# Score phase: the Vector engine's step semaphores and their thresholds reworked

A Trainium2 kernel in raw Bass, reviewed for correctness before it was run.

## The reference

~~~python
import numpy as np
import jax
import jax.numpy as jnp
def _softmax(x, axis=-1):
    return jax.nn.softmax(x, axis=axis)
def _gelu(x):
    return jax.nn.gelu(x, approximate=True)
def _silu(x):
    return jax.nn.silu(x)
def _sigmoid(x):
    return jax.nn.sigmoid(x)
def _layernorm(x, axis=-1, eps=1e-05):
    m = jnp.mean(x, axis=axis, keepdims=True)
    v = jnp.var(x, axis=axis, keepdims=True)
    return (x - m) / jnp.sqrt(v + eps)
def _scatter_add(tgt, idx, src, axis=0):
    return tgt.at[idx].add(src)
def _segment_sum(src, seg, n):
    return jax.ops.segment_sum(src, seg, n)
kernel_name = 'mk_gnn_resnorm_d1_gnn_r8_e66906'
def setup_inputs(seed: int=0):
    np.random.seed(seed)
    _w = jnp.asarray
    def _rec_inputs():
        import jax
        import jax.numpy as jnp
        _gk = jax.random.key(seed)
        x = -6.415e-05 + 1 * jax.random.normal(jax.random.fold_in(_gk, 1), (2500, 512), jnp.float32)
        src = jax.random.randint(jax.random.fold_in(_gk, 2), (40000,), 0, 2500, jnp.int32)
        dst = jax.random.randint(jax.random.fold_in(_gk, 3), (40000,), 0, 2500, jnp.int32)
        _o = jnp.argsort(dst, stable=True)
        src = src[_o]
        dst = dst[_o]
        edge_type_10 = jax.random.randint(jax.random.fold_in(_gk, 12), (40000,), 0, 10, jnp.int32)
        edge_weight = 0.000747931 + 0.998196 * jax.random.normal(jax.random.fold_in(_gk, 13), (40000,), jnp.float32)
        return (x, src, dst, edge_type_10, edge_weight)
    x, src, dst, edge_type_10, edge_weight = _rec_inputs()
    def _L0_gnn_setup():
        import jax, jax.numpy as jnp
        import numpy as np
        N, E, H, D, C, L = (2500, 40000, 8, 64, 512, 2)
        def layer_norm(x, g, b, eps=1e-05):
            mu = x.mean(-1, keepdims=True)
            var = ((x - mu) ** 2).mean(-1, keepdims=True)
            return (x - mu) / jnp.sqrt(var + eps) * g + b
        key = jax.random.key(seed)
        ks = jax.random.split(key, 14)
        s = 0.02
        x = jax.random.normal(ks[0], (N, C), jnp.float32)
        edge_index = jax.random.randint(ks[1], (2, E), 0, N, jnp.int32)
        edge_type = jax.random.randint(ks[2], (E,), 0, 10, jnp.int32)
        edge_repre = jax.random.normal(ks[3], (E,), jnp.float32)
        Wq = jax.random.normal(ks[4], (L, C, C), jnp.float32) * s
        Wk = jax.random.normal(ks[5], (L, C, C), jnp.float32) * s
        Wv = jax.random.normal(ks[6], (L, C, C), jnp.float32) * s
        Ws = jax.random.normal(ks[7], (L, C, C), jnp.float32) * s
        bq = jnp.zeros((L, C), jnp.float32)
        bk = jnp.zeros((L, C), jnp.float32)
        bv = jnp.zeros((L, C), jnp.float32)
        bs = jnp.zeros((L, C), jnp.float32)
        W1 = jax.random.normal(ks[8], (C, 2 * C), jnp.float32) * s
        b1 = jnp.zeros((2 * C,), jnp.float32)
        W2 = jax.random.normal(ks[9], (2 * C, C), jnp.float32) * s
        b2 = jnp.zeros((C,), jnp.float32)
        ln_g = jnp.ones((C,), jnp.float32)
        ln_b = jnp.zeros((C,), jnp.float32)
        return {'x': x, 'edge_index': edge_index, 'edge_type': edge_type, 'edge_repre': edge_repre, 'Wq': Wq, 'bq': bq, 'Wk': Wk, 'bk': bk, 'Wv': Wv, 'bv': bv, 'Ws': Ws, 'bs': bs, 'W1': W1, 'b1': b1, 'W2': W2, 'b2': b2, 'ln_g': ln_g, 'ln_b': ln_b}
    _L0_gnn_all = _L0_gnn_setup()
    _L0_gnn_in = {k: v for k, v in _L0_gnn_all.items() if k in ('Wq', 'bq', 'Wk', 'bk', 'Wv', 'bv', 'Ws', 'bs', 'W1', 'b1', 'W2', 'b2', 'ln_g', 'ln_b')}
    del _L0_gnn_all
    return {'x': x, 'src': src, 'dst': dst, 'edge_type_10': edge_type_10, 'edge_weight': edge_weight, 'L0_gnn_Wq': _L0_gnn_in['Wq'], 'L0_gnn_bq': _L0_gnn_in['bq'], 'L0_gnn_Wk': _L0_gnn_in['Wk'], 'L0_gnn_bk': _L0_gnn_in['bk'], 'L0_gnn_Wv': _L0_gnn_in['Wv'], 'L0_gnn_bv': _L0_gnn_in['bv'], 'L0_gnn_Ws': _L0_gnn_in['Ws'], 'L0_gnn_bs': _L0_gnn_in['bs'], 'L0_gnn_W1': _L0_gnn_in['W1'], 'L0_gnn_b1': _L0_gnn_in['b1'], 'L0_gnn_W2': _L0_gnn_in['W2'], 'L0_gnn_b2': _L0_gnn_in['b2'], 'L0_gnn_ln_g': _L0_gnn_in['ln_g'], 'L0_gnn_ln_b': _L0_gnn_in['ln_b']}
def reference(x, src, dst, edge_type_10, edge_weight, L0_gnn_Wq, L0_gnn_bq, L0_gnn_Wk, L0_gnn_bk, L0_gnn_Wv, L0_gnn_bv, L0_gnn_Ws, L0_gnn_bs, L0_gnn_W1, L0_gnn_b1, L0_gnn_W2, L0_gnn_b2, L0_gnn_ln_g, L0_gnn_ln_b):
    import jax
    import jax.numpy as jnp
    def _L0_gnn_ref(x, edge_index, edge_type, edge_repre, Wq, bq, Wk, bk, Wv, bv, Ws, bs, W1, b1, W2, b2, ln_g, ln_b):
        import jax, jax.numpy as jnp
        import numpy as np
        N, E, H, D, C, L = (2500, 40000, 8, 64, 512, 2)
        def layer_norm(x, g, b, eps=1e-05):
            mu = x.mean(-1, keepdims=True)
            var = ((x - mu) ** 2).mean(-1, keepdims=True)
            return (x - mu) / jnp.sqrt(var + eps) * g + b
        src, dst = (edge_index[0], edge_index[1])
        enc = x
        scale = 1.0 / jnp.sqrt(jnp.float32(D))
        for l in range(L):
            q = (x @ Wq[l] + bq[l]).reshape(N, H, D)
            k = (x @ Wk[l] + bk[l]).reshape(N, H, D)
            v = (x @ Wv[l] + bv[l]).reshape(N, H, D)
            a = (q[dst] * k[src]).sum(-1) * scale
            amax = jax.ops.segment_max(a, dst, num_segments=N)
            amax = jnp.where(jnp.isfinite(amax), amax, 0.0)
            e = jnp.exp(a - amax[dst])
            denom = jax.ops.segment_sum(e, dst, num_segments=N)
            alpha = e / (denom[dst] + 1e-16)
            agg = jax.ops.segment_sum(alpha[:, :, None] * v[src], dst, num_segments=N).reshape(N, C)
            x = agg + (x @ Ws[l] + bs[l]) + enc
        x = layer_norm(x, ln_g, ln_b)
        x = jax.nn.relu(x @ W1 + b1) @ W2 + b2 + x
        x = layer_norm(x, ln_g, ln_b)
        return x + enc
    edge_index = jnp.stack([src, dst])
    x = _layernorm(x + _L0_gnn_ref(x, edge_index, edge_type_10, edge_weight, L0_gnn_Wq, L0_gnn_bq, L0_gnn_Wk, L0_gnn_bk, L0_gnn_Wv, L0_gnn_bv, L0_gnn_Ws, L0_gnn_bs, L0_gnn_W1, L0_gnn_b1, L0_gnn_W2, L0_gnn_b2, L0_gnn_ln_g, L0_gnn_ln_b), axis=-1)
    return x
_drawn_inputs = setup_inputs
def setup_inputs(seed=0):
    import zlib
    import numpy as np
    out = dict(_drawn_inputs(seed))
    spreads = {'L0_gnn_bq': (0.0, 0.8),
     'L0_gnn_bk': (0.0, 0.8),
     'L0_gnn_bv': (0.0, 0.1),
     'L0_gnn_bs': (0.0, 0.1),
     'L0_gnn_b1': (0.0, 0.542),
     'L0_gnn_b2': (0.0, 0.1),
     'L0_gnn_ln_g': (1.0, 0.2),
     'L0_gnn_ln_b': (0.0, 0.1)}
    factors = {'L0_gnn_Wq': 5.039, 'L0_gnn_Wk': 4.929}
    for name, (base, spread) in spreads.items():
        noise = np.random.default_rng([zlib.crc32(name.encode()), seed]).standard_normal(out[name].shape)
        drawn = base * np.exp(spread * noise) if base else spread * noise
        out[name] = jnp.asarray(drawn.astype(out[name].dtype))
    for name, factor in factors.items():
        out[name] = (out[name] * factor).astype(out[name].dtype)
    return out
~~~

## The kernel before

This version passed the check below.

Parts that the change does not touch are left out, as marked.

~~~python
import concourse.bass as bass
from concourse import mybir
from contextlib import ExitStack
F32 = mybir.dt.float32
F32R = mybir.dt.float32r
U8 = mybir.dt.uint8
I32 = mybir.dt.int32
ALU = mybir.AluOpType
ACT = mybir.ActivationFunctionType
AX = mybir.AxisListType
P = 128
NODES, EDGES, C, HEADS, LAYERS = 2500, 40000, 512, 8, 2
HID = 2 * C
D = C // HEADS
KC = C // P
FC = HID // P
BLOCKS = -(-NODES // P)
ROWS = BLOCKS * P
TPS = 2
SE = TPS * P
EDGE_ROWS = -(-EDGES // SE)
STEPS = EDGE_ROWS + BLOCKS - 1
TILES = STEPS * TPS
STEP_GROUPS = 2
TABLE = STEP_GROUPS * P
CHUNKS = P // HEADS
CT = TILES // CHUNKS
SLOTS = CT * P
HALF = 8
BODY = 2 * HALF
LISTED = STEPS + HALF
RING, V_RING = HALF, BODY
PRODS = 2
EVS, SUMS = 4, 2
HOT_STEPS, HOTS = 2, 4
PAIR = HOT_STEPS * SE
AGG = C + HEADS
DVE_HEADS1, DVE_HEADS2 = 6, 5
XS = 4
LOCALS = 4
BIASES = 4
KEY_BIAS = slice(96, 98)
NONE = 255
OUTS = 3
SIDE = 3 * KC + 1
PER_STEP = -(-OUTS * SIDE // HALF)
BIG = 1e30
PAD_DST = 1 << 20
EPS = 1e-5
assert STEPS % BODY == 0 and TILES % CHUNKS == 0 and STEPS + HALF <= TABLE
Q_BY = 6
# ... lines 52 to 54 left out
class Phase:
    def __init__(self, nc, stack, tag):
        self.nc, self.stack, self.tag, self.sems = nc, stack, tag, []
    def sb(self, name, shape, dt=F32):
        return self.stack.enter_context(self.nc.sbuf_tensor(f"{self.tag}_{name}", shape, dt))
    def ps(self, name, shape):
        return self.stack.enter_context(self.nc.psum_tensor(f"{self.tag}_{name}", shape, F32))
    def sem(self, name):
        self.sems.append(self.nc.alloc_semaphore(f"{self.tag}_{name}"))
# ... lines 64 to 74 left out
def eight_values(nc, engine, row, n, largest):
    return nc.values_load_multi_w_load_instructions(
        row[0:1, bass.ds(n, HALF)], engines=[engine], min_val=0, max_val=largest,
        skip_runtime_bounds_check_because="made on the chip as the number of a block, below BLOCKS for every step")[1]
def build_constants(nc, k):
    with ExitStack() as stack:
# ... lines 81 to 84 left out
        with nc.Block() as block:
# ... lines 86 to 90 left out
            def _(dve):
# ... lines 92 to 96 left out
                link(nc.vector.tensor_copy(k.iota_col[:], col_i[:]))
                link(nc.vector.tensor_scalar(k.ident[:], k.iota_row[:], k.iota_col[:, 0:1], None, ALU.is_equal))
def split_product(nc, out, a_hi, a_lo, b_hi, b_lo, chunks, begins=True, ends=True):
    n = 3 * len(chunks)
# ... lines 101 to 106 left out
def first_keys(nc, k):
    with ExitStack() as stack:
        ph = Phase(nc, stack, "keys0")
        KS = 4
# ... lines 111 to 127 left out
        first_row, stop_row, n_steps, steps_end, steps_start, passed, rank, order = (
            ph.sb(n, [P, BLOCKS]) for n in ("first_row", "stop_row", "n_steps", "steps_end", "steps_start", "passed", "rank", "order"))
        before, steps_before = ph.sb("before", [P, BLOCKS, BLOCKS]), ph.sb("steps_before", [P, BLOCKS, BLOCKS])
        step_no = ph.sb("step_no", [P, STEP_GROUPS])
        begun, active = ph.sb("begun", [P, STEP_GROUPS, BLOCKS]), ph.sb("active", [P, STEP_GROUPS, BLOCKS])
# ... lines 133 to 148 left out
        QUART = 512 // P
        QUARTS = -(-CT // QUART)
# ... lines 151 to 155 left out
        k_raw_in = [ph.sem("k_raw_in0"), ph.sem("k_raw_in1")]
        raw_in = [None] + [ph.sem(f"raw_in{i}") for i in range(1, len(matrices))]
        k_hi, k_lo, w_hi, w_lo = (ph.sem(n) for n in ("k_hi", "k_lo", "w_hi", "w_lo"))
        bias_in, rows_in, rows_hi, rows_split, rows_put = (ph.sem(n) for n in ("bias_in", "rows_in", "rows_hi", "rows_split", "rows_put"))
# ... lines 160 to 169 left out
        TABLES_AT, KEYS_AT, ENDS_AT = 11, 13, 16
# ... lines 171 to 176 left out
        with nc.Block() as block:
# ... lines 178 to 220 left out
            def _(pool):
# ... lines 222 to 224 left out
                for g in range(STEP_GROUPS):
                    at = bass.IndirectOffsetOnAxis(ap=row_i[:, g:g + 1], axis=0)
                    nc.gpsimd.indirect_dma_start(src_i[:, g, :], None, k.src, at).then_inc(src_in, 16)
                    nc.gpsimd.indirect_dma_start(sdst_i[:, g, :], None,
                                                 k.dst.rearrange("(r e) -> r e", e=SE), at).then_inc(sdst_in, 16)
                pool.wait_ge(src_in, 16 * STEP_GROUPS)
# ... lines 231 to 349 left out
            def _(dve):
# ... lines 351 to 375 left out
                def sizes():
                    dve.wait_ge(summed, 1)
                    link(v.tensor_copy(start[:], small[:, 0:BLOCKS + 1]))
                    link(v.tensor_copy(start_i[:], start[:]))
                    link(v.tensor_scalar(start_i[:], start_i[:], SE.bit_length() - 1, None, ALU.logical_shift_right))
                    link(v.tensor_copy(first_row[:], start_i[:, 0:BLOCKS]))
                    link(v.tensor_scalar(stop_row[:], start[:, 1:], float(SE - 1), None, ALU.add))
                    link(v.tensor_copy(start_i[:, 0:BLOCKS], stop_row[:]))
                    link(v.tensor_scalar(start_i[:], start_i[:], SE.bit_length() - 1, None, ALU.logical_shift_right))
                    link(v.tensor_copy(stop_row[:], start_i[:, 0:BLOCKS]))
                    link(v.tensor_tensor(n_steps[:], stop_row[:], first_row[:], ALU.subtract))
                    link(v.tensor_tensor(passed[:], start[:, 1:], start[:, 0:BLOCKS], ALU.is_gt))
                    link(v.tensor_tensor(n_steps[:], n_steps[:], passed[:], ALU.mult))
                def ranks():
                    link(v.scalar_tensor_tensor(rank[:], n_steps[:], float(P), numbers, ALU.mult, ALU.subtract))
                    link(v.tensor_tensor(before[:], rank[:].unsqueeze(1).to_broadcast([P, BLOCKS, BLOCKS]),
                                         rank[:].unsqueeze(2).to_broadcast([P, BLOCKS, BLOCKS]), ALU.is_gt))
                    link(v.tensor_tensor(steps_before[:], before[:], n_steps[:].unsqueeze(1).to_broadcast([P, BLOCKS, BLOCKS]),
                                         ALU.mult))
                    link(v.tensor_reduce(steps_start[:], steps_before[:], AX.X, ALU.add))
                    link(v.tensor_tensor(steps_end[:], steps_start[:], n_steps[:], ALU.add))
                def blocks_of_steps():
                    v.tensor_copy(of_block[:, 0, :], numbers)
                    v.tensor_reduce(of_block[:, 1, :], before[:], AX.X, ALU.add)
                    v.tensor_tensor(of_block[:, 2, :], first_row[:], steps_start[:], ALU.subtract)
                    link(v.tensor_scalar(of_block[:, 3, :], numbers, float(P), float(-BLOCKS * P), ALU.mult, ALU.add))
                    for g in range(STEP_GROUPS):
                        last = v.tensor_scalar(step_no[:, g:g + 1], k.iota_col[:], float(g * P), None, ALU.add)
                    link(last)
                    by_group = lambda a: a[:].unsqueeze(1).to_broadcast([P, STEP_GROUPS, BLOCKS])
# ... lines 406 to 409 left out
                def rows_of_steps():
# ... lines 411 to 414 left out
                    link(v.tensor_reduce(of_step[:].rearrange("p g i -> p (g i)"),
                                         picked[:].rearrange("p g i b -> p (g i) b"), AX.X, ALU.add))
                    link(v.tensor_tensor(row_no[:], of_step[:, :, 2], step_no[:], ALU.add))
                    link(v.tensor_scalar(row_no[:], row_no[:], float(EDGE_ROWS - 1), 0.0, ALU.min, ALU.max))
                    v.tensor_copy(row_i[:], row_no[:]).then_inc(rows_known, 1)
                    v.tensor_scalar(block_lo[:], of_step[:, :, 3], float(BLOCKS * P), None, ALU.add).then_inc(lo_known, 1)
                def order_of_blocks():
                    places = of_block[:, 1, :].unsqueeze(1).to_broadcast([P, BLOCKS, BLOCKS])
                    link(v.tensor_tensor(before[:], places, numbers.unsqueeze(2).to_broadcast([P, BLOCKS, BLOCKS]), ALU.is_equal))
                    link(v.tensor_tensor(before[:], before[:], numbers.unsqueeze(1).to_broadcast([P, BLOCKS, BLOCKS]), ALU.mult))
                    link(v.tensor_reduce(order[:], before[:], AX.X, ALU.add))
                    v.tensor_copy(k.order_row[:], order[0:1, :])
                def own_edges():
                    dve.wait_ge(edges_cast, 1)
                    dve.wait_ge(lo_known, 1)
                    for g in range(STEP_GROUPS):
                        last = v.tensor_scalar(local[:, g, :], sdst_f[:, g, :], block_lo[:, g:g + 1], None, ALU.subtract)
                    link(last)
                    link(v.tensor_scalar(inside[:], local[:], 0.0, None, ALU.is_ge))
                    link(v.scalar_tensor_tensor(inside[:], local[:], float(P), inside[:], ALU.is_lt, ALU.mult))
                def only_own(out, of, none):
                    link(v.scalar_tensor_tensor(out[:], of[:], float(-none), inside[:], ALU.add, ALU.mult))
                    return v.tensor_scalar(out[:], out[:], float(none), None, ALU.add)
                def local_numbers():
                    link(only_own(local, local, NONE))
# ... lines 440 to 459 left out
                def scale_starts():
                    v.tensor_scalar(fresh[:, 1:SLOTS], fresh[:, 1:SLOTS], -BIG, None, ALU.mult).then_inc(fresh_known, 1)
                def link_chunks():
                    dve.wait_ge(ends_turned, 1)
# ... lines 464 to 527 left out
def gather_rows(nc, k, pool, table, rows, sources, index, held, first_index, wait_index, asked, arrived, rows_used):
# ... lines 529 to 533 left out
    pool.wait_ge(first_index, 1)
    def gather_half(half, turn, times):
        wait_index(half, turn, times)
        for s in range(HALF):
            for used in rows_used:
                pool.wait_ge(used, HALF * half + s + 1)
            pool.sem_inc(asked, 1)
            slot = (HALF * turn + s) % ring
            for t in range(TPS):
                at = bass.IndirectOffsetOnAxis(ap=index[:, turn, s * TPS + t:s * TPS + t + 1], axis=0)
                nc.gpsimd.indirect_dma_start(rows[:, slot, t, :], None, table, at).then_inc(arrived[slot], 16)
    with pool.Fori(0, halves // turns) as it:
        for turn in range(turns):
# ... lines 547 to 549 left out
def score(nc, k, layer):
    with ExitStack() as stack:
        ph = Phase(nc, stack, f"score{layer}")
        spare = [0]
        def in_work(n):
            spare[0] += n
            return k.work[:, spare[0] - n:spare[0]]
        rows = in_work(RING * TPS * C).rearrange("p (r t n) -> p r t n", t=TPS, n=C)
        prod = in_work(PRODS * TPS * C).rearrange("p (r t n) -> p r t n", t=TPS, n=C)
        index = in_work(2 * HALF * TPS).bitcast(I32).rearrange("p (q n) -> p q n", q=2)
        tally = in_work(2 * HALF * TPS * (HEADS - DVE_HEADS1)).rearrange("p (u t h) -> p u t h", u=2, h=HEADS - DVE_HEADS1)
        later = layer > 0
        if later:
            with ExitStack() as early:
                early.enter_context(nc.sbuf_tensor("score_pad", [P, BLOCKS * 2 * C - 2 * KC * C], F32))
                w_raw = early.enter_context(nc.sbuf_tensor("score_w_raw", [P, 2, KC, C], F32))
        q = ph.sb("q", [P, BLOCKS * 2 * C], F32R)
        hot = ph.sb("hot", [P, 2, PAIR], F32R)
        local = ph.sb("local", [P, LOCALS, PAIR], U8)
        v_out, skip = ph.sb("v_out", [P, C]), ph.sb("skip", [P, C])
        xt = ph.sb("xt", [P, 2, 2, KC, P], F32R)
        q_ps = [ph.ps(f"q_ps{i}", [P, TPS, C]) for i in range(2)]
        new_q, new_v, new_skip = (ph.ps(n, [P, C]) for n in ("new_q", "new_v", "new_skip"))
        q_at = lambda b, part: q[:, bass.ds(b * (2 * C) + part * C, C)]
        gathered_before = layer * STEPS // RING
        first_index, index_ready = ph.sem("first_index"), ph.sem("index_ready")
        asked = ph.sem("asked")
        local_in = [ph.sem(f"local_in{i}") for i in range(LOCALS)]
        squared, hot_ready, q_ready = ph.sem("squared"), ph.sem("hot_ready"), ph.sem("q_ready")
        multiplied, act_summed, dve_summed = ph.sem("multiplied"), ph.sem("act_summed"), ph.sem("dve_summed")
        xt_in = [ph.sem("xt_in0"), ph.sem("xt_in1")]
        base_in = ph.sem("base_in")
        q_product, q_high, q_split = ph.sem("q_product"), ph.sem("q_high"), ph.sem("q_split")
        v_product, v_done, v_stored = ph.sem("v_product"), ph.sem("v_done"), ph.sem("v_stored")
        skip_product, skip_done, skip_stored = ph.sem("skip_product"), ph.sem("skip_done"), ph.sem("skip_stored")
        if later:
            w_raw_in = [ph.sem("w_raw_in0"), ph.sem("w_raw_in1")]
            w_hi, w_lo = ph.sem("w_hi"), ph.sem("w_lo")
            matrices, split_at = (k.Wv, k.Ws), (k.w_v, k.w_skip)
        LOOPS = STEPS // BODY
        FULL = (BLOCKS - 1) // 2
        PAIRS = HALF // HOT_STEPS
        assert FULL * 2 + 1 == BLOCKS - 1 and LOOPS == FULL + 2
        with nc.Block() as block:
            @block.gpsimd
            def _(pool):
                gather_rows(nc, k, pool, k.k_d, rows, k.src_t[:].rearrange("p s t -> p (s t)"), index, 1, first_index,
                            lambda half, turn, times: pool.wait_ge(index_ready, half + 1), asked, k.k_in, [multiplied])
            @block.sync
            def _(sp):
                def load_local(pair, slot):
                    sp.dma_start(local[:, slot, :], k.local_d[bass.ds(sp.snap(pair * PAIR), PAIR)].partition_broadcast(P)
                                 ).then_inc(local_in[slot], 16)
                def first_node(place):
                    return sp.snap(sp.value_load(k.order_row[0:1, bass.ds(place, 1)], min_val=0, max_val=BLOCKS - 1) * P)
                def load_xt(node, u):
                    sp.dma_start(xt[:, u].rearrange("p a c n -> p (a c n)").bitcast(F32), k.xt_d[bass.ds(node, P), :]
# ... lines 607 to 617 left out
                def run_half(half, q, skip_before, place, next_place, now_base):
                    locals_of(half, (0,))
                    if skip_before is not None:
                        store_skip(half, skip_before)
                    locals_of(half, (1,))
                    if now_base:
                        node = first_node(place)
                        sp.wait_ge(skip_stored, 16 * half)
                        load_base(node)
                    if next_place is not None:
                        node = first_node(next_place)
                        sp.wait_ge(skip_product, half)
                        load_xt(node, q)
                    locals_of(half, (2, 3))
                    if place is not None:
                        node = first_node(place)
                        sp.wait_ge(v_done, half + 2)
# ... lines 635 to 647 left out
                load_base(first_node(1))
                locals_of(0, (0, 1))
                node = first_node(2)
                sp.wait_ge(q_product, 1)
                load_xt(node, 0)
                locals_of(0, (2, 3))
                node = first_node(1)
                sp.wait_ge(v_done, 2)
                sp.dma_start(k.v_d[bass.ds(node, P), :], v_out[:]).then_inc(v_stored, 16)
                run_half(1, 1, 1, 2, 3, True)
                with sp.Fori(1, FULL) as it:
                    for q in range(2):
                        half = 2 * it + q
                        run_half(half, q, half, half + 1, half + 2, True)
                h = 2 * FULL
                run_half(h, 0, h, h + 1, 0, True)
                run_half(h + 1, 1, h + 1, 0, None, True)
                locals_of(h + 2, (0,))
                store_skip(h + 2, 0)
                locals_of(h + 2, (1, 2, 3))
                sp.wait_ge(v_stored, 16 * (BLOCKS + 1))
                sp.wait_ge(skip_stored, 16 * BLOCKS)
            @block.tensor
            def _(pe):
                pe.sem_inc(q_ready, 1)
                def product(item, u, half):
                    which, i = item // SIDE, item % SIDE
                    c, n = (KC, 0) if i == SIDE - 1 else (i // 3, i % 3)
                    out, w, done = ((new_q, k.wq, q_product), (new_v, k.w_v, v_product), (new_skip, k.w_skip, skip_product))[which]
                    if i == 0:
                        if which == 0:
                            pe.wait_ge(q_split, half + 1)
                        elif which == 1:
                            pe.wait_ge(v_done, half + 1)
                        else:
                            pe.wait_ge(skip_done, half + 1)
                        if later and which > 0:
                            pe.wait_ge(w_lo, which)
                    at = slice(32 * which, 32 * which + 2)
                    ins = side_product(nc, out[:], xt[:, u], w, k.bias[at, :], k.ones[at, :].bitcast(F32R), c, n)
                    if i == SIDE - 1:
                        ins.then_inc(done, 1)
                def body(it, sides):
                    for h in range(2):
                        half = 2 * it + h
                        u = 1 - h
                        items = {"all": range(OUTS * SIDE), "rest": range(SIDE, OUTS * SIDE), None: ()}[sides[h]]
                        places = eight_values(nc, mybir.EngineType.PE, k.place_row, HALF * half, BLOCKS - 1)
                        for s in range(HALF):
# ... lines 697 to 700 left out
                            if s == Q_BY and sides[h] == "all":
                                pe.wait_ge(q_split, half + 2)
                            pe.wait_ge(multiplied, n + RING - 1)
                            parts = q[:, bass.ds(place * (2 * C), 2 * C)]
                            for t in range(TPS):
                                e = (s % HOT_STEPS * TPS + t) * P
                                for part in range(2):
                                    last = nc.tensor.matmul(q_ps[s % 2][:, t, :], hot[:, s // HOT_STEPS % 2, e:e + P],
                                                            parts[:, part * C:(part + 1) * C], start=part == 0, stop=part == 1)
                            last.then_inc(q_ready, 1)
                            for i in range(s * PER_STEP, (s + 1) * PER_STEP):
                                if i < len(items):
                                    if i == 0:
                                        pe.wait_ge(xt_in[u], 16 * (it + h + 1))
                                    product(items[i], u, half)
                pe.wait_ge(xt_in[0], 16)
                for i in range(SIDE):
                    c, n = (KC, 0) if i == SIDE - 1 else (i // 3, i % 3)
                    last = side_product(nc, new_q[:], xt[:, 0], k.wq, k.bias[0:2, :], k.ones[0:2, :].bitcast(F32R), c, n)
                last.then_inc(q_product, 1)
                pe.wait_ge(q_split, 1)
                with pe.Fori(0, FULL) as it:
                    body(it, ("all", "all"))
                body(FULL, ("all", "rest"))
                body(FULL + 1, (None, None))
            @block.vector
            def _(dve):
                def multiply(n, s, times):
                    dve.wait_ge(k.k_in[s % RING], 16 * TPS * (gathered_before + times))
                    dve.wait_ge(q_ready, n + 2)
                    dve.wait_ge(act_summed, n + 1)
                    dve.wait_ge(dve_summed, n + 1)
                    nc.vector.tensor_tensor(prod[:, s % PRODS], q_ps[s % 2][:], rows[:, s % RING], ALU.mult
                                            ).then_inc(multiplied, 1)
                def add_up(n, s, heads):
                    dve.wait_ge(multiplied, n + RING + 1)
                    nc.vector.tensor_reduce(
                        k.edge[:, bass.ds(n * TPS, TPS), 0:heads],
                        prod[:, s % PRODS, :, 0:heads * D].rearrange("p t (h d) -> p t h d", d=D), AX.X, ALU.add
                    ).then_inc(dve_summed, 1)
                def q_low(place):
                    dve.wait_ge(q_high, place + 1)
                    nc.vector.tensor_tensor(q_at(place, 1), new_q[:], q_at(place, 0).bitcast(F32), ALU.subtract
                                            ).then_inc(q_split, 1)
                def take_skip(half):
                    dve.wait_ge(skip_product, half)
                    dve.wait_ge(base_in, 16 * half)
                    nc.vector.tensor_tensor(skip[:], new_skip[:], skip[:], ALU.add).then_inc(skip_done, 1)
                sources = k.src_t[:].rearrange("p s t -> p (s t)")
                dve.sem_inc(index_ready, 1)
                dve.sem_inc(multiplied, RING)
                dve.sem_inc(dve_summed, PRODS)
                dve.sem_inc(v_stored, 16)
                dve.sem_inc(v_done, 1)
                dve.sem_inc(skip_done, 1)
                def weight_low(i):
                    dve.wait_ge(w_hi, i + 1)
                    nc.vector.tensor_tensor(split_at[i][1][:], w_raw[:, i], split_at[i][0][:].bitcast(F32), ALU.subtract
                                            ).then_inc(w_lo, 1)
                def body(it, sides, heads, last, weights=False):
                    for h in range(2):
                        half = 2 * it + h
                        n = BODY * it + HALF * h
                        ends = last and h == 1
                        for s in range(HALF):
                            multiply(n + s, s, half + 1)
                            if s == 0 and not ends:
                                nc.vector.tensor_copy(index[:, 1 - h, :], sources[:, bass.ds((half + 1) * HALF * TPS, HALF * TPS)]
                                                      ).then_inc(index_ready, 1)
                            if s > 0:
                                add_up(n + s - 1, s - 1, heads)
                            if weights and h == 0 and s == 1:
                                weight_low(1)
                            if s == 1 and sides[h][0]:
                                take_skip(half)
                            if s == 4 and sides[h][1]:
                                q_low(half + 1)
                        add_up(n + HALF - 1, HALF - 1, heads)
                q_low(0)
                if later:
                    weight_low(0)
                body(0, ((False, True), (True, True)), DVE_HEADS1, False, later)
                with dve.Fori(1, FULL) as it:
                    body(it, ((True, True), (True, True)), DVE_HEADS1, False)
                body(FULL, ((True, True), (True, False)), DVE_HEADS1, False)
                body(FULL + 1, ((True, False), (False, False)), DVE_HEADS1, True)
            @block.scalar
            def _(act):
                def q_hi(place):
                    act.wait_ge(q_product, place + 1)
                    nc.scalar.activation(q_at(place, 0), new_q[:], ACT.Copy).then_inc(q_high, 1)
                def take_v(half):
                    act.wait_ge(v_product, half + 1)
                    act.wait_ge(v_stored, 16 * (half + 1))
                    nc.scalar.activation(v_out[:], new_v[:], ACT.Copy).then_inc(v_done, 1)
                def keep(half, h, heads):
                    act.wait_ge(act_summed, HALF * half + (HALF + PRODS))
                    nc.scalar.copy(k.edge[:, bass.ds(half * (HALF * TPS), HALF * TPS), heads:HEADS],
                                   tally[:, h, :, 0:HEADS - heads])
                def one_hot(pair, part, slot, times):
                    act.wait_ge(local_in[part], 16 * times)
                    nc.scalar.activation(hot[:, slot, :], local[:, part, :], ACT.Square, bias=k.iota_col[:, 0:1], scale=-1.0
                                         ).then_inc(squared, 1)
                    act.wait_ge(squared, pair + 1)
                    nc.scalar.activation(hot[:, slot, :], hot[:, slot, :].bitcast(F32), ACT.Relu, bias=k.ones[:, 0:1], scale=-1.0
                                         ).then_inc(hot_ready, 1)
                act.sem_inc(act_summed, PRODS)
                def weight_high(i):
                    act.wait_ge(w_raw_in[i], 16)
                    nc.scalar.activation(split_at[i][0][:], w_raw[:, i], ACT.Copy).then_inc(w_hi, 1)
                one_hot(0, 0, 0, 1)
                q_hi(0)
                if later:
                    weight_high(0)
                def body(it, sides, heads, weights=False, ends=False):
                    for s in range(BODY):
                        half = 2 * it + s // HALF
                        n = BODY * it + s
                        act.wait_ge(multiplied, n + RING + 1)
                        if s % HOT_STEPS == 0 and not (ends and s == BODY - HOT_STEPS):
                            ahead = s % HALF // HOT_STEPS + 1
                            one_hot(PAIRS * half + ahead, ahead % LOCALS, ahead % 2, half + ahead // LOCALS + 1)
                        for t in range(TPS):
                            for h in range(heads, HEADS):
                                at = prod[:, s % PRODS, t, h * D:(h + 1) * D]
                                last = nc.scalar.activation(
                                    at, at, ACT.Copy,
                                    accum_out=tally[:, s // HALF, s % HALF * TPS + t, h - heads:h - heads + 1])
                        last.then_inc(act_summed, 1)
                        if weights and s == 0:
                            weight_high(1)
                        if s == HALF + 1:
                            keep(2 * it, 0, heads)
                        if s % HALF == 3 and sides[s // HALF][0]:
                            q_hi(half + 1)
                        if s % HALF == 6 and sides[s // HALF][1]:
                            take_v(half)
                    keep(2 * it + 1, 1, heads)
                if later:
                    body(0, ((True, True), (True, True)), DVE_HEADS1, True)
# ... lines 841 to 845 left out
def soften_collect(nc, k, layer):
    more = layer + 1 < LAYERS
    with ExitStack() as stack:
# ... lines 849 to 854 left out
        TURNS = 2 * V_RING // HALF
# ... lines 856 to 863 left out
        with ExitStack() as early:
            fresh, fwd, bwd = (early.enter_context(nc.sbuf_tensor(f"coll{layer}_{n}", [P, w], F32))
                               for n, w in (("fresh", SLOTS + 1), ("fwd", SLOTS), ("bwd", SLOTS)))
        if more:
            w_k = [ph.sb(f"w_k_{part}", [P, KC, C], F32R) for part in ("hi", "lo")]
            with ExitStack() as once:
                raw = once.enter_context(nc.sbuf_tensor("coll_raw", [P, 2, KC // 2, C], F32))
                rows_raw = once.enter_context(nc.sbuf_tensor("coll_rows_raw", [BIASES, C], F32))
                rows_hi, rows_lo = (once.enter_context(nc.sbuf_tensor(f"coll_rows_{part}", [BIASES, C], F32R)) for part in ("hi", "lo"))
# ... lines 873 to 907 left out
        LOOPS = STEPS // BODY
        HALVES = STEPS // HALF
        READY = 3
        assert all(-(-STEPS * (j + 1) // (BLOCKS * HALF)) <= j + READY for j in range(BLOCKS - 1)) and HALVES == BLOCKS - 1 + READY
        FIRST = READY // 2 + 1
# ... lines 913 to 916 left out
        QUART = 4
        QUARTS = -(-CT // QUART)
# ... lines 919 to 924 left out
        with nc.Block() as block:
            @block.gpsimd
            def _(pool):
                nc.gpsimd.tensor_copy(src_up[:], flip(k.src_t[:, 0:STEPS].rearrange("p s t -> p (s t)"))).then_inc(sources_turned, 1)
                pool.wait_ge(sources_turned, 1)
                gather_rows(nc, k, pool, k.v_d, rows, src_up[:], index, TURNS - 1, first_index,
                            lambda half, turn, times: pool.wait_ge(index_in[turn], 16 * (times + 1)), asked, k.v_in, [ev_dve, ev_act])
            @block.sync
            def _(sp):
# ... lines 934 to 943 left out
                def first_node(j):
                    return sp.snap(node_block(sp, j) * P)
                def load_skip(j):
                    node = first_node(j)
# ... lines 948 to 965 left out
                for turn in range(TURNS - 1):
                    sp.sem_inc(index_in[turn], 16)
                sp.wait_ge(first_index, 1)
                load(TURNS - 1, TURNS - 1)
# ... lines 970 to 1010 left out
            def _(pe):
# ... lines 1012 to 1045 left out
                def body(it, turns, products):
                    for s in range(BODY):
                        n = BODY * it + s
                        h = s // HALF
                        if s % HOT_STEPS == 0:
                            pe.wait_ge(hot_ready, BODY // HOT_STEPS * it + s // HOT_STEPS + 1)
                        step = pe.snap(n + (V_RING + 1))
                        pe.wait_ge(ev_dve, step)
                        pe.wait_ge(ev_act, step)
                        pe.wait_ge(added, step)
                        for t in range(TPS):
                            m = hot[:, s // HOT_STEPS % HOTS, (s % HOT_STEPS) * TPS + t, :]
# ... lines 1058 to 1079 left out
            def _(dve):
                dve.sem_inc(ev_dve, V_RING)
                link = chain(dve, steps)
                v = nc.vector
                scan = lambda out, flags, data, first: v.tensor_tensor_scan(out, flags, data, first, ALU.add, ALU.max)
                before, after = fresh[:, 0:SLOTS], fresh[:, 1:SLOTS + 1]
                v.tensor_copy(fwd[:].rearrange("p (g c h) -> p g c h", g=CT, h=HEADS), scores).then_inc(sorted_out, 1)
                for t in seeds:
# ... lines 1088 to 1094 left out
                dve.wait_ge(fresh_in, 16)
                link(scan(fwd[:], before, big[:, 0:SLOTS], -BIG))
                scan(flip(bwd), flip(after), flip(big[:, 0:SLOTS]), -BIG).then_inc(ends_ready, 1)
                dve.wait_ge(ends_turned, 1)
# ... lines 1099 to 1108 left out
                link(v.tensor_copy(carry_col[:], cols[:, 0:2]))
                link(scan(fwd[:], before, big[:, 0:SLOTS], carry_col[:, 0:1]))
                link(scan(flip(bwd), flip(after), flip(big[:, 0:SLOTS]), carry_col[:, 1:2]))
                quarters = [slice(g * P, min(g + QUART, CT) * P) for g in range(0, CT, QUART)]
# ... lines 1113 to 1125 left out
                def place_e(half, u):
                    at = bass.ds(half * (HALF * TPS), HALF * TPS)
                    nc.vector.tensor_copy(e_ps[:, u], k.edge[:, at, 0:DVE_HEADS2]).then_inc(e_placed, 1)
                def weigh(n, s, times, half):
                    if s % HALF == 0:
                        dve.wait_ge(e_placed, half + 1)
                    dve.wait_ge(k.v_in[s % V_RING], 16 * TPS * (gathered_before + times))
                    cut = DVE_HEADS2 * D
                    nc.vector.tensor_tensor(
# ... lines 1135 to 1152 left out
                def assemble(j, own, part):
                    sums_at, total = (block_sums(own)[:, at] for at in (slice(0, C), slice(C, AGG)))
                    if part == 0:
                        v.tensor_scalar(inv[:], total, 1e-16, None, ALU.add).then_inc(x_steps, 1)
                        dve.wait_ge(x_steps, 3 * j + 1)
                        v.reciprocal(inv[:], inv[:]).then_inc(x_steps, 1)
# ... lines 1159 to 1167 left out
                def low_part(j, u):
                    dve.wait_ge(hi_ready, j + 1)
                    v.tensor_tensor(flat_xt(u, 1), xt_ps, flat_xt(u, 0).bitcast(F32), ALU.subtract).then_inc(lo_ready, 1)
                dve.sem_inc(summed, EVS)
                dve.sem_inc(added, V_RING + SUMS)
                if more:
                    dve.sem_inc(lo_ready, 1)
                dve.wait_ge(tables_up, 1)
                dve.wait_ge(less_max, QUARTS)
# ... lines 1177 to 1232 left out
            def _(act):
                act.sem_inc(ev_act, V_RING)
                nc.scalar.activation(k.work[:], k.ones[:, 0:1].to_broadcast([P, BLOCKS * AGG]), ACT.Copy, scale=0.0
                                     ).then_inc(cleared, 1)
# ... lines 1237 to 1316 left out
def finish(nc, k):
    GB = 4
    GROUPS = BLOCKS // GB
    GN = GB * P
    ZS = 4
    with ExitStack() as stack:
# ... lines 1323 to 1340 left out
        PIECES = 4
        with ExitStack() as early:
            raw_t = early.enter_context(nc.sbuf_tensor("mlp_raw", [P, PIECES, KC, C], F32))
# ... lines 1344 to 1669 left out
def graph_attention(nc, x, src, dst, Wq, bq, Wk, bk, Wv, bv, Ws, bs, W1, b1, W2, b2, ln_g, ln_b, out):
# ... lines 1671 to 1674 left out
    k.k_d, k.v_d = (nc.dram_tensor(n, [ROWS, C], F32).ap() for n in ("k_rows", "v_rows"))
    k.skip_d = [nc.dram_tensor(f"skip_rows{layer}", [ROWS, C], F32).ap() for layer in range(LAYERS)]
    k.fresh_d = nc.dram_tensor("segment_starts", [P, SLOTS + 1], F32).ap()
    k.xt_d = nc.dram_tensor("x_turned", [ROWS, 2 * C], F32).ap()
    k.local_d = nc.dram_tensor("local_dst", [TABLE * SE], U8).ap()
# ... lines 1680 to 1708 left out
_WEIGHTS = ["Wq", "bq", "Wk", "bk", "Wv", "bv", "Ws", "bs", "W1", "b1", "W2", "b2", "ln_g", "ln_b"]
def kernel(**inputs):
# ... lines 1711 to 1723 left out
    args = {n: nc.dram_tensor(f"in_{n}", a.shape, mybir.dt.from_np(a.dtype), kind="ExternalInput").ap()
            for n, a in arrays.items()}
    out = nc.dram_tensor("out_0", (NODES, C), F32, kind="ExternalOutput").ap()
# ... lines 1727 to 1730 left out
~~~

## The change

The score loop multiplies gathered key rows by the selected queries on the Vector engine and sums the products per head on the Vector and Scalar engines. The change starts `q_ready` and `act_summed` at values aligned with `multiplied`, so one snapped register `step` serves a step's waits on `q_ready`, `act_summed` and `multiplied`. It drops `dve_summed`, which ordered the Vector engine's reduction of a product buffer against its own later overwrite of it, and leaves that pair to the engine's program order. The aim is less register arithmetic and fewer waits per step on the Vector queue.

~~~diff
--- before.py
+++ after.py
@@ -575,9 +575,9 @@
         first_index, index_ready = ph.sem("first_index"), ph.sem("index_ready")
         asked = ph.sem("asked")
         local_in = [ph.sem(f"local_in{i}") for i in range(LOCALS)]
         squared, hot_ready, q_ready = ph.sem("squared"), ph.sem("hot_ready"), ph.sem("q_ready")
-        multiplied, act_summed, dve_summed = ph.sem("multiplied"), ph.sem("act_summed"), ph.sem("dve_summed")
+        multiplied, act_summed = ph.sem("multiplied"), ph.sem("act_summed")
         xt_in = [ph.sem("xt_in0"), ph.sem("xt_in1")]
         base_in = ph.sem("base_in")
         q_product, q_high, q_split = ph.sem("q_product"), ph.sem("q_high"), ph.sem("q_split")
         v_product, v_done, v_stored = ph.sem("v_product"), ph.sem("v_done"), ph.sem("v_stored")
@@ -668,9 +668,9 @@
                 sp.wait_ge(v_stored, 16 * (BLOCKS + 1))
                 sp.wait_ge(skip_stored, 16 * BLOCKS)
             @block.tensor
             def _(pe):
-                pe.sem_inc(q_ready, 1)
+                pe.sem_inc(q_ready, RING)
                 def product(item, u, half):
                     which, i = item // SIDE, item % SIDE
                     c, n = (KC, 0) if i == SIDE - 1 else (i // 3, i % 3)
                     out, w, done = ((new_q, k.wq, q_product), (new_v, k.w_v, v_product), (new_skip, k.w_skip, skip_product))[which]
@@ -724,21 +724,19 @@
                 body(FULL, ("all", "rest"))
                 body(FULL + 1, (None, None))
             @block.vector
             def _(dve):
-                def multiply(n, s, times):
+                def multiply(step, s, times):
                     dve.wait_ge(k.k_in[s % RING], 16 * TPS * (gathered_before + times))
-                    dve.wait_ge(q_ready, n + 2)
-                    dve.wait_ge(act_summed, n + 1)
-                    dve.wait_ge(dve_summed, n + 1)
+                    dve.wait_ge(q_ready, step)
+                    dve.wait_ge(act_summed, step)
                     nc.vector.tensor_tensor(prod[:, s % PRODS], q_ps[s % 2][:], rows[:, s % RING], ALU.mult
                                             ).then_inc(multiplied, 1)
-                def add_up(n, s, heads):
-                    dve.wait_ge(multiplied, n + RING + 1)
+                def add_up(n, step, s, heads):
+                    dve.wait_ge(multiplied, step)
                     nc.vector.tensor_reduce(
                         k.edge[:, bass.ds(n * TPS, TPS), 0:heads],
-                        prod[:, s % PRODS, :, 0:heads * D].rearrange("p t (h d) -> p t h d", d=D), AX.X, ALU.add
-                    ).then_inc(dve_summed, 1)
+                        prod[:, s % PRODS, :, 0:heads * D].rearrange("p t (h d) -> p t h d", d=D), AX.X, ALU.add)
                 def q_low(place):
                     dve.wait_ge(q_high, place + 1)
                     nc.vector.tensor_tensor(q_at(place, 1), new_q[:], q_at(place, 0).bitcast(F32), ALU.subtract
                                             ).then_inc(q_split, 1)
@@ -748,9 +746,8 @@
                     nc.vector.tensor_tensor(skip[:], new_skip[:], skip[:], ALU.add).then_inc(skip_done, 1)
                 sources = k.src_t[:].rearrange("p s t -> p (s t)")
                 dve.sem_inc(index_ready, 1)
                 dve.sem_inc(multiplied, RING)
-                dve.sem_inc(dve_summed, PRODS)
                 dve.sem_inc(v_stored, 16)
                 dve.sem_inc(v_done, 1)
                 dve.sem_inc(skip_done, 1)
                 def weight_low(i):
@@ -761,22 +758,24 @@
                     for h in range(2):
                         half = 2 * it + h
                         n = BODY * it + HALF * h
                         ends = last and h == 1
+                        step = None
                         for s in range(HALF):
-                            multiply(n + s, s, half + 1)
+                            before, step = step, dve.snap(n + (s + RING + 1))
+                            multiply(step, s, half + 1)
                             if s == 0 and not ends:
                                 nc.vector.tensor_copy(index[:, 1 - h, :], sources[:, bass.ds((half + 1) * HALF * TPS, HALF * TPS)]
                                                       ).then_inc(index_ready, 1)
                             if s > 0:
-                                add_up(n + s - 1, s - 1, heads)
+                                add_up(n + s - 1, before, s - 1, heads)
                             if weights and h == 0 and s == 1:
                                 weight_low(1)
                             if s == 1 and sides[h][0]:
                                 take_skip(half)
                             if s == 4 and sides[h][1]:
                                 q_low(half + 1)
-                        add_up(n + HALF - 1, HALF - 1, heads)
+                        add_up(n + HALF - 1, step, HALF - 1, heads)
                 q_low(0)
                 if later:
                     weight_low(0)
                 body(0, ((False, True), (True, True)), DVE_HEADS1, False, later)
@@ -793,9 +792,9 @@
                     act.wait_ge(v_product, half + 1)
                     act.wait_ge(v_stored, 16 * (half + 1))
                     nc.scalar.activation(v_out[:], new_v[:], ACT.Copy).then_inc(v_done, 1)
                 def keep(half, h, heads):
-                    act.wait_ge(act_summed, HALF * half + (HALF + PRODS))
+                    act.wait_ge(act_summed, HALF * half + (HALF + PRODS + RING))
                     nc.scalar.copy(k.edge[:, bass.ds(half * (HALF * TPS), HALF * TPS), heads:HEADS],
                                    tally[:, h, :, 0:HEADS - heads])
                 def one_hot(pair, part, slot, times):
                     act.wait_ge(local_in[part], 16 * times)
@@ -803,9 +802,9 @@
                                          ).then_inc(squared, 1)
                     act.wait_ge(squared, pair + 1)
                     nc.scalar.activation(hot[:, slot, :], hot[:, slot, :].bitcast(F32), ACT.Relu, bias=k.ones[:, 0:1], scale=-1.0
                                          ).then_inc(hot_ready, 1)
-                act.sem_inc(act_summed, PRODS)
+                act.sem_inc(act_summed, PRODS + RING)
                 def weight_high(i):
                     act.wait_ge(w_raw_in[i], 16)
                     nc.scalar.activation(split_at[i][0][:], w_raw[:, i], ACT.Copy).then_inc(w_hi, 1)
                 one_hot(0, 0, 0, 1)
~~~

## The check

The check is the build for the chip, then a run in the instruction-level simulator with its race detector on. The run must end, and the outputs must be finite and agree with the reference within bounds. The ways it can end:

A. it passes
B. a data race: two accesses to the same memory (SBUF, PSUM or DRAM) that nothing orders, a PSUM bank conflict among them
C. a semaphore race: a wait that different increments can meet, or an increment or clear that is not ordered with a wait and can change what the wait sees
D. deadlock or hang: instructions wait on each other for ever, whether the build finds the cycle, the simulator stops, or the run times out
E. NaN or inf turns up in an output or on the way
F. wrong values: finite, but they differ from the reference by more than the check allows
G. a read of memory that was never written or still holds another tile's data, or an access out of bounds
H. the build refuses the kernel: no space, an operand or instruction that the hardware rules do not allow, or a check of the builder such as low-precision accumulation
I. the chip stops the program with an error

## The review, before the run

Constants: RING = HALF = 8, BODY = 16, PRODS = 2. EDGE_ROWS = 157 and BLOCKS = 20, so STEPS = 176 and there are 11 bodies. For global step n, `dve.snap(n + (s + RING + 1))` gives n + 9.

**Semaphore counts**
- `q_ready`: PE now starts it at 8 and adds one per step. Waiting for n + 9 needs n + 1 products, as did 1 initial against n + 2. Only PE raises it.
- `act_summed`: it starts at PRODS + RING = 10. Waiting for n + 9 needs n − 1 Scalar steps, so step n − 2 is finished, as did 2 against n + 1. Only ACT raises it.
- `keep`: the wait is 8·half + 18. Removing the initial 10 leaves 8·half + 8 Scalar steps, as before; half 0 needs exactly eight.
- `multiplied`: the initial 8 is unchanged. `add_up` of step n − 1 receives `before`, which is (n − 1) + 9 and needs n multiplies, so the read after write on `prod` is still waited for. The last `add_up` of a half receives `step` for s = 7, which is right.
- `before` is None only at s = 0, where `if s > 0` skips its use. `step = None` is reset per half, after the trailing `add_up`.
- No visible wait on `q_ready` or `act_summed` is left at an old threshold. The omitted Sync lines handle `local`, `xt`, base and skip transfers, whose natural guards are other semaphores.

**Deadlock.** Every threshold asks for the same event as before, and one wait is gone. No new cycle can form.

**Registers and snap.** The unrolled `body(0, ...)` passes integers to `snap`. `sp.snap(pair * PAIR)` appears to get integers in the prologue too. The collect phase already does `step = pe.snap(n + (V_RING + 1))` sixteen times per body and passes it to `wait_ge`. Here at most two snaps are live at once.

**`prod`, the place that deserves the least trust.** Inside a half, from its third step on, the Vector order is multiply(n − 1), add_up(n − 2), multiply(n). `add_up(n - 2)` reads `prod[:, n % 2]`, and the next product overwrites that slot. Formerly `dve.wait_ge(dve_summed, n + 1)` made the reduction complete first. Now only Vector program order separates them, and the pair is a write after a read.

The engine runs its queue in order and streams elements. The Trainium skill page "VectorE: DVE Perf Modes" describes a drain between operations and measures only read after write as unsafe without a semaphore. The earlier reads should therefore precede the later writes, and the values should be right.

What remains open is whether the race detector demands a completion signal for a same-engine write after read. The existing code is not decisive. `keep` reads `tally` with no increment and ACT later rewrites it, but signals of many later steps lie between. `link(last)` in `own_edges` shows that completion within one engine counts as ordered.

The Scalar part of `prod`, heads 6 and 7, is still guarded by `act_summed`. Heads 0 to 5 are touched only by the Vector engine.

**`k.edge`.** `add_up` no longer signals anything. It writes heads 0:6 and `keep` writes heads 6:8, so the elements are disjoint. Before the change the `keep` closing a body was already unordered with `add_up` of its last steps, and that passed. The reader is in the next phase. The closing `keep` also ends its block with an unsignalled write to `k.edge`, so the block boundary supplies that order.

**`q_ps`.** PE waits `multiplied >= n + RING - 1`, so step n − 2 has been consumed before its buffer is rewritten. Unchanged.

**`rows` and `index`.** Pool waits on `multiplied`, and the index copy follows multiply(s = 0). Unchanged.

**Other sequences.** `q_low`, `take_skip` and `weight_low` keep their own semaphores. None relied on `dve_summed`.

**Numerics, shapes, PSUM banks.** Operands, dtypes and accumulation flags are untouched.

Every count closes. The one remaining risk is the detector's treatment of the Vector engine's write after read.

Chances: A 0.69, B 0.22, C 0.02, D 0.02, E 0.01, F 0.01, G 0.01, H 0.02, I 0.00.

Forecast: A

## The result

The version failed with a data race.

~~~text
RaceCondition: Single-core race (core 0)
WRITE(all_work) without proper synchronization with prior op READ(all_work) which is DVE instruction #155, but this WRITE is only synchronized with DVE instructions through #152.
Prior Instruction I-3052 : DVE TensorReduce wait:S[score0_multiplied]>=9 out=[dt.float32@graph_edge_set:[[2816, 128], [8, 2], [1, 6]]] in=[dt.float32@all_work_set+8192:[[10400, 128], [512, 2], [64, 6], [1, 64]]] op=AluOpType.add axis=AxisListType.X 
Current Instruction I-3056 : DVE TensorTensor wait:S[score0_act_summed]>=11 out=[dt.float32@all_work_set+8192:[[10400, 128], [1, 1024]]] in=[dt.float32@score0_q_ps0_set:[[1024, 128], [1, 1024]], dt.float32@all_work_set+2048:[[10400, 128], [1, 1024]]] op=AluOpType.mult  update:S[score0_multiplied]++1
~~~

## The repair

A later version passed the same check. Against the failing version:

~~~diff
--- before.py
+++ after.py
@@ -570,19 +570,19 @@
         xt = ph.sb("xt", [P, 2, 2, KC, P], F32R)
         q_ps = [ph.ps(f"q_ps{i}", [P, TPS, C]) for i in range(2)]
         new_q, new_v, new_skip = (ph.ps(n, [P, C]) for n in ("new_q", "new_v", "new_skip"))
         q_at = lambda b, part: q[:, bass.ds(b * (2 * C) + part * C, C)]
         gathered_before = layer * STEPS // RING
         first_index, index_ready = ph.sem("first_index"), ph.sem("index_ready")
         asked = ph.sem("asked")
         local_in = [ph.sem(f"local_in{i}") for i in range(LOCALS)]
         squared, hot_ready, q_ready = ph.sem("squared"), ph.sem("hot_ready"), ph.sem("q_ready")
-        multiplied, act_summed = ph.sem("multiplied"), ph.sem("act_summed")
+        multiplied, act_summed, dve_summed = ph.sem("multiplied"), ph.sem("act_summed"), ph.sem("dve_summed")
         xt_in = [ph.sem("xt_in0"), ph.sem("xt_in1")]
         base_in = ph.sem("base_in")
         q_product, q_high, q_split = ph.sem("q_product"), ph.sem("q_high"), ph.sem("q_split")
         v_product, v_done, v_stored = ph.sem("v_product"), ph.sem("v_done"), ph.sem("v_stored")
         skip_product, skip_done, skip_stored = ph.sem("skip_product"), ph.sem("skip_done"), ph.sem("skip_stored")
         if later:
             w_raw_in = [ph.sem("w_raw_in0"), ph.sem("w_raw_in1")]
             w_hi, w_lo = ph.sem("w_hi"), ph.sem("w_lo")
             matrices, split_at = (k.Wv, k.Ws), (k.w_v, k.w_skip)
@@ -723,36 +723,39 @@
                     body(it, ("all", "all"))
                 body(FULL, ("all", "rest"))
                 body(FULL + 1, (None, None))
             @block.vector
             def _(dve):
                 def multiply(step, s, times):
                     dve.wait_ge(k.k_in[s % RING], 16 * TPS * (gathered_before + times))
                     dve.wait_ge(q_ready, step)
                     dve.wait_ge(act_summed, step)
+                    dve.wait_ge(dve_summed, step)
                     nc.vector.tensor_tensor(prod[:, s % PRODS], q_ps[s % 2][:], rows[:, s % RING], ALU.mult
                                             ).then_inc(multiplied, 1)
                 def add_up(n, step, s, heads):
                     dve.wait_ge(multiplied, step)
                     nc.vector.tensor_reduce(
                         k.edge[:, bass.ds(n * TPS, TPS), 0:heads],
-                        prod[:, s % PRODS, :, 0:heads * D].rearrange("p t (h d) -> p t h d", d=D), AX.X, ALU.add)
+                        prod[:, s % PRODS, :, 0:heads * D].rearrange("p t (h d) -> p t h d", d=D), AX.X, ALU.add
+                    ).then_inc(dve_summed, 1)
                 def q_low(place):
                     dve.wait_ge(q_high, place + 1)
                     nc.vector.tensor_tensor(q_at(place, 1), new_q[:], q_at(place, 0).bitcast(F32), ALU.subtract
                                             ).then_inc(q_split, 1)
                 def take_skip(half):
                     dve.wait_ge(skip_product, half)
                     dve.wait_ge(base_in, 16 * half)
                     nc.vector.tensor_tensor(skip[:], new_skip[:], skip[:], ALU.add).then_inc(skip_done, 1)
                 sources = k.src_t[:].rearrange("p s t -> p (s t)")
                 dve.sem_inc(index_ready, 1)
                 dve.sem_inc(multiplied, RING)
+                dve.sem_inc(dve_summed, PRODS + RING)
                 dve.sem_inc(v_stored, 16)
                 dve.sem_inc(v_done, 1)
                 dve.sem_inc(skip_done, 1)
                 def weight_low(i):
                     dve.wait_ge(w_hi, i + 1)
                     nc.vector.tensor_tensor(split_at[i][1][:], w_raw[:, i], split_at[i][0][:].bitcast(F32), ALU.subtract
                                             ).then_inc(w_lo, 1)
                 def body(it, sides, heads, last, weights=False):
                     for h in range(2):
~~~

## Which parts matter

Each of these was run through the same check:

- only the part of the repair at lines 579 to 579 (from `multiplied, act_summed = ph.sem("multiplied"), ph.sem("act_summed")`) of the failing version: failed with a data race, as before
- the repair without its part at lines 732 to 732 (from `nc.vector.tensor_tensor(prod[:, s % PRODS], q_ps[s % 2][:], rows[:, s `) of the failing version: failed with a data race, as before
- the repair without its part at lines 738 to 738 (from `prod[:, s % PRODS, :, 0:heads * D].rearrange("p t (h d) -> p t h d", d`) of the failing version: deadlocked ("DeadlockException: Deadlock detected! / simulate(): machine quiescent with 7 timeline(s) still parked — deadlock: /   core 0 I-1199: parked on SemWait { wait: SyncWait { sync_type: semaphore, id: 136, ant_name: Some("score0_multiplied"), wait_mode: sem_ge_reg, wait_value: None, wait_reg: Some("Pool_tmp_1196") }, receive_overhead_ns: 8 }")
- the repair without its part at lines 750 to 750 (from `dve.sem_inc(v_stored, 16)`) of the failing version: deadlocked ("DeadlockException: Deadlock detected! / simulate(): machine quiescent with 7 timeline(s) still parked — deadlock: /   core 0 I-1315: parked on SemWait { wait: SyncWait { sync_type: semaphore, id: 134, ant_name: Some("score0_hot_ready"), wait_mode: sem_ge_imm, wait_value: Some(2), wait_reg: None }, receive_overhead_ns: 0 }")

## Why

**The fault.** The change removed the only wait that proved a reduction had finished reading its `prod` buffer before the next product overwrote it. Besides the declaration, the lines that went were `dve.wait_ge(dve_summed, n + 1)` in `multiply`, the `.then_inc(dve_summed, 1)` on the `tensor_reduce`, and `dve.sem_inc(dve_summed, PRODS)`.

**Reading the message.** The current instruction waits for `score0_act_summed` >= 11. With `step` = n + 9, that is multiply(2) of layer 0. Its input at offset 2048 is `rows` slot 2, at 1024 elements per slot. Its output at offset 8192 is the first `prod` slot, because `rows` takes 8 · 2 · 512 = 8192 elements.

The prior instruction waits for `score0_multiplied` >= 9 and writes the start of `k.edge`, so it is add_up(0), which reads that same slot. The pair is a write after a read.

**Order of events.** The Vector queue in the first trip holds multiply(0), the `index` copy, multiply(1), add_up(0), multiply(2). No wait ahead of multiply(2) proves a Vector instruction later than multiply(0) finished:
- `act_summed` >= 11 is the initial 10 plus one Scalar step. That step waited for `multiplied` >= 9, which is 8 plus multiply(0).
- `q_ready` >= 11 is 8 plus three PE products. The third waited for `multiplied` >= 2 + 7 = 9, again multiply(0).
- add_up(0) itself waited for 9.

The tool says the write is synchronized through #152 and the reader is #155. Counting back from add_up(0) over multiply(1) and the copy puts multiply(0) at #152. This assumes that the tool numbers these four consecutively. Here the detector did not take the Vector engine's program order as ordering.

By the same arithmetic, multiply(n) proves no more of its reused slot than multiply(n − 2), which always precedes add_up(n − 2). Step 2 is the first reuse of a slot.

**The repair.** It restores `dve_summed`, with its start aligned to the new thresholds. From PRODS + RING = 10, multiply(0) and multiply(1) pass at 9 and 10. Multiply(2) waits for 11, which only add_up(0)'s completion supplies. That orders the two accesses by a completion signal, so it removes the unordered pair that the check reported rather than hiding it.

The runs of parts separate the lines:
- `dve.wait_ge(dve_summed, step)` is what removes the race. Without it the race returns.
- The increment in `add_up` makes that wait reachable. Without it the semaphore stays at 10, multiply(2) waits for 11, and `multiplied` stays at 10. Pool is among those parked on it.
- `dve.sem_inc(dve_summed, PRODS + RING)` is needed too. Without it multiply(0) waits for 9 from 0, ahead of every `add_up` in code order. ACT then waits for `multiplied` >= 9 before building the next one-hot pair, which fits the parked wait for `hot_ready` >= 2.
- The declaration alone leaves the race.

The raised starts of `q_ready` and `act_summed`, the `keep` threshold and the snapped `step` stay in the passing version, so they do not by themselves cause the failure.

**Not settled.** No run shows wrong values from the missing wait, and no other way of ordering the pair was run.

## On a chip

Nothing shown settles whether a chip would give wrong values here. The skill page "VectorE: DVE Perf Modes" measures staleness for a same-engine read after write with no semaphore and says the drain between operations is no data-visibility fence, but it gives no measurement for this write after a read. The queue is in order and the reduction reads first, but the page also says that a next operation which is not held starts before the pipeline is empty, so that order is not proof that the reads are over.

## The review in hindsight

The review found the exact pair, `add_up` against the multiply two steps later, and named it as the place of least trust, but gave B only 0.22 and forecast A.

One piece of its evidence does not reach this pair: "`link(last)` in `own_edges` shows that completion within one engine counts as ordered". That code leaves an earlier instruction unsignalled but links a later one before the dependent read. At most it shows that a signal from a later instruction covers an earlier one. It does not show that program order alone is enough.

Applied here, the question is which signal raised at or after add_up(n − 2) multiply(n) waits for. The code answers it. `add_up` raises nothing any more. `act_summed` and `q_ready` at n + 9 both lead back to multiply(n − 2), which stands before add_up(n − 2), as does every multiply that an `add_up` ahead of multiply(n) waited for. No signal covers the read.

The comparison with `tally` was set aside for the right reason, that later signals lie between, and the same test applied to `prod` finds none. The review kept the detector's demand as an open question, and the forecast still leaned on the chip's likely behaviour. The semaphore counts, the `keep` threshold and the snapped registers were judged correctly, and the passing repair bears them out.

## What to carry to other kernels

When a change drops a semaphore between two instructions of one engine, look for another completion signal, raised by the first instruction or a later one of that engine, that the second one waits for; in this check program order on the Vector engine did not order a write after a read. Trace each remaining wait back, through the other engines, to the last instruction it proves finished, and compare that with the reader's place in code order. When a removed semaphore is put back beside rebased thresholds, its wait, its increment and its starting value belong together: here leaving out the increment or the start deadlocked.
